# A change to a kernel

A Trainium2 kernel in Tile. Each change is traced through the code before it is run; then its result is given, and at the end why.

## The inputs

The reference program's inputs, by name, type and shape:

~~~text
L0_attn_x: float32 [8, 512, 128]
L0_attn_W_in: float32 [4, 128, 776]
L0_attn_conv_w: float32 [4, 512, 4]
L0_attn_conv_b: float32 [4, 512]
L0_attn_dt_bias: float32 [4, 8]
L0_attn_A_log: float32 [4, 8]
L0_attn_D: float32 [4, 8]
L0_attn_gate_norm_w: float32 [4, 256]
L0_attn_W_out: float32 [4, 256, 128]
L0_attn_block_norm_w: float32 [4, 128]
L0_attn_final_norm_w: float32 [128]
L0_ffn_norm_weight: float32 [128]
L0_ffn_router_w: float32 [8, 128]
L0_ffn_sw1: float32 [128, 512]
L0_ffn_sb1: float32 [512]
L0_ffn_sw2: float32 [512, 128]
L0_ffn_sb2: float32 [128]
L0_ffn_ew1: float32 [8, 128, 512]
L0_ffn_eb1: float32 [8, 512]
L0_ffn_ew2: float32 [8, 512, 128]
L0_ffn_eb2: float32 [8, 128]
L0_c: float32 [8, 128]
L0_wmod: float32 [128, 768]
~~~

## The kernel

This version passes the check below. Parts that the changes do not touch are left out, as marked.

~~~python
from contextlib import ExitStack
import concourse.bass as bass
import concourse.tile as tile
from concourse import mybir
from concourse._compat import with_exitstack
from concourse.masks import make_identity
F32 = mybir.dt.float32
I32 = mybir.dt.int32
AF = mybir.ActivationFunctionType
ALU = mybir.AluOpType
AX = mybir.AxisListType
PSUM = bass.MemoryType.PSUM
P = 128
Q = 128
HD = 32
GROUP = 2
TT = 256
LEAD = 4
LOG1P = (
    0.99999997,
    -0.499994931,
    0.333190968,
    -0.248429818,
    0.191060051,
# ... lines 25 to 57 left out
):
    nc = tc.nc
    B, L, DM = x.shape
    NL, _, NPROJ = W_in.shape
    DI = W_out.shape[1]
    NH = D.shape[1]
    E, _, FH = ew1.shape
    NC = L // Q
    NB = DI // P
    NX = NB + 2
    KT = conv_w.shape[2]
    HB = P // HD
    FK = FH // P
# ... lines 71 to 74 left out
    NT = (2 * T + E * (TT - 1)) // TT
    RW = DM + 2
    const = ctx.enter_context(tc.tile_pool(name="const", bufs=1))
    stay = ctx.enter_context(tc.tile_pool(name="stay", bufs=B // 2))
    small = ctx.enter_context(tc.tile_pool(name="small", bufs=4))
    norm = ctx.enter_context(tc.tile_pool(name="norm", bufs=4))
    into = ctx.enter_context(tc.tile_pool(name="into", bufs=3))
# ... lines 82 to 108 left out
    mhalf = const.tile([P, 2 * NC], F32, name="mhalf")
# ... lines 110 to 112 left out
    scb = const.tile([P, B, P], F32, name="scb")
# ... lines 114 to 145 left out
    def layernorm_mod(xt, scale, shift, ht, name, on_pool):
        st = small.tile([P, NC, 6], F32, tag="st", name=f"st{name}")
        mv = small.tile([P, NC, 2], F32, tag="mv", name=f"mv{name}")
        rs = small.tile([P, NC], F32, tag="rs", name=f"rs{name}")
# ... lines 150 to 175 left out
    def rms_transposed(b, eps, wcol, name, bank, pool, on_pool=False):
        ht = hs[b]
        ss = small.tile([P, NC], F32, tag="ss", name=f"ss{name}")
        squares(ht, ss)
        yield
        rs = small.tile([P, NC], F32, tag="rs", name=f"rr{name}")
        rsqrt(rs, ss, 1.0 / DM, eps)
        yield
        hn = norm.tile([P, NC, DM], F32, tag="hn", name=f"hn{name}")
# ... lines 185 to 190 left out
        pt = bank(f"pt{name}")
# ... lines 192 to 196 left out
    hTs, hp, xp, xs = {}, {}, {}, {}
    G2 = 2 * NC
    fp = ctx.enter_context(tc.tile_pool(name="fp", bufs=1))
    fx = ctx.enter_context(tc.tile_pool(name="fx", bufs=B // 2))
    frow = ctx.enter_context(tc.tile_pool(name="frow", bufs=2))
    f2 = ctx.enter_context(tc.tile_pool(name="f2", bufs=2))
    lists = ctx.enter_context(tc.tile_pool(name="lists", bufs=1, space=bass.MemoryType.DRAM))
    rwT = fp.tile([P, E], F32, name="rwT")
    b1 = fp.tile([P, E1, FK], F32, name="b1")
# ... lines 206 to 211 left out
    taken = [fp.tile([P, E], F32, name="taken0")]
    xg = lists.tile([E * ER + TT, RW], F32, name="xg")
    yg = lists.tile([2 * T + NT * TT, DM], F32, name="yg")
    mods = lists.tile([B, 4, DM], F32, name="mods")
# ... lines 216 to 228 left out
    def prepare_experts(pool):
# ... lines 230 to 232 left out
        mod, mag = (pool.tile([P, NH, Q], F32, tag="dV", name=n)[:, :4, :DM] for n in ("mod", "mag"))
# ... lines 234 to 238 left out
        nc.gpsimd.iota(rank, pattern=[[-1, E]], base=E, channel_multiplier=0, **exact)
        nc.gpsimd.iota(base, pattern=[[ER, E]], base=0, channel_multiplier=0, **exact)
        yield
        nc.vector.tensor_scalar_max(mag[:B, :2, :], mag[:B, :2, :], 0.25)
        for k in range(2):
            nc.vector.scalar_tensor_tensor(
                mod[:B, 3 * k, :], mag[:B, 2 + k, :], -1.0, mag[:B, k, :], ALU.add, ALU.mult
            )
        nc.gpsimd.tensor_sub(below, upto, ident)
        nc.gpsimd.iota(tok, pattern=[[L, 2], [1, NC]], base=0, channel_multiplier=NC, **exact)
# ... lines 249 to 251 left out
        nc.sync.dma_start(mods, mod[:B])
        yield
        with nc.allow_non_contiguous_dma(reason="small parameters, laid out once"):
            nc.sync.dma_start(rwT, router_w.rearrange("e d -> d e"))
            nc.sync.dma_start(b1[:, :E, :], eb1.rearrange("e (k p) -> p e k", p=P))
            nc.sync.dma_start(b1[:, E, :], sb1.rearrange("(k p) -> p k", p=P))
# ... lines 258 to 264 stand in the diff
        for d in dims:
# ... lines 266 to 274 stand in the diff
        for _ in range(3):
            nc.vector.tensor_mul(t, y, y)
            nc.vector.scalar_tensor_tensor(t, t, -0.5, v, ALU.mult, ALU.mult)
            nc.vector.scalar_tensor_tensor(y, t, 1.5, y, ALU.add, ALU.mult)
# ... lines 279 to 297 stand in the diff
        md = []
        for b in seqs:
            md.append(norm.tile([P, NC, DM], F32, tag="hn", name=f"md{b}"))
            nc.sync.dma_start(
                md[-1].rearrange("p k d -> p (k d)"), mods[b].rearrange("k d -> (k d)").partition_broadcast(P)
# ... lines 303 to 315 stand in the diff
        mv = small.tile([P, G2, 2], F32, tag="pmv", name=f"mvF{g}")[:, :n]
        for i in range(len(seqs)):
            yield one("DVE", 1.3), (), None
            st = small.tile([P, NC, 6], F32, tag="st", name=f"stF{g}_{i}")
            for s in range(NC):
# ... lines 321 to 330 stand in the diff
            if j % 2 == 0:
                yield one("ACT", 0.85), (), None
            nc.scalar.activation(
                h[:, j, :], xt[:, j, :], AF.Identity, bias=off[:, j : j + 1], scale=rs[:, j : j + 1]
            )
        for i, t in enumerate(parts):
            for k in (2, 1):
# ... lines 338 to 350 stand in the diff
            if j % 2 == 0:
                yield one("ACT", 0.75), (), None
# ... lines 353 to 366 stand in the diff
                pr[:, j * E : (j + 1) * E],
                hTx[b0 + j // NC][:, j % NC * P : (j % NC + 1) * P],
                rwT,
# ... lines 370 to 372 left out
        def t3(tag):
            return f2.tile([P, G2, E], F32, tag=tag, name=f"{tag}{g}")[:, :n]
        def t2(tag):
            return f2.tile([P, G2], F32, tag=tag, name=f"{tag}{g}")[:, :n]
# ... lines 377 to 382 stand in the diff
        rk = rank.unsqueeze(1).to_broadcast([P, n, E])
        nc.vector.tensor_scalar_add(p, p, 1.0)
        nc.vector.reciprocal(p, p)
# ... lines 386 to 394 left out
        yield one("DVE", 1.8), (), None
        rest = t3("rest")
        nc.vector.scalar_tensor_tensor(rest, oh1, -2.0, p, ALU.mult, ALU.add)
# ... lines 398 to 404 stand in the diff
        while w < n:
            dst = t3(f"sum{w}")
            nc.vector.tensor_copy(dst[:, :w, :], src[:, :w, :])
            nc.vector.tensor_add(dst[:, w:, :], src[:, w:, :], src[:, : n - w, :])
            src, w = dst, 2 * w
# ... lines 410 to 419 stand in the diff
        for c, w in enumerate((m1, m2)):
            nc.vector.tensor_mul(rows[c][:, :, DM], w, den)
        pos = rest
        nc.vector.tensor_add(
            pos, pp[:, :m].rearrange("p (s e) -> p s e", e=E), base.unsqueeze(1).to_broadcast([P, n, E])
        )
        for c, oh in enumerate((oh1, oh2)):
            nc.vector.tensor_mul(oh, oh, pos)
            ix = frow.tile([P, G2], mybir.dt.uint32, tag=f"ix{c}", name=f"ix{c}_{g}")[:, :n]
            at = t2(f"at{c}")
            nc.vector.tensor_reduce(at, oh, AX.X, ALU.add)
            nc.vector.tensor_copy(ix, at)
            for j in range(n):
                scatters.append((g, rows[c][:, j, :], ix[:, j : j + 1]))
    scatters = []
    def send():
        for g, seqs in enumerate(sets):
            for k in range(2 * NC * len(seqs)):
                last = k == 2 * NC * len(seqs) - 1
                yield one("POOL", 1.27), (("sorted", g),), ("sent", g) if last else None
                of, row, ix = scatters.pop(0)
                assert of == g
                scatter(xg, row, ix, "rows")
    def scatter(to, of, ix, group):
        i = nc.gpsimd.indirect_dma_start(
            out=to, out_offset=bass.IndirectOffsetOnAxis(ap=ix, axis=0), in_=of, in_offset=None
        )
        tc.declare_no_dep(i.ins, group=group, reason="the rows that they write are distinct")
        tc.add_to_no_dep_group(group, i.ins)
    front = ctx.enter_context(ExitStack())
    xbp = front.enter_context(tc.tile_pool(name="xbp", bufs=5, side="right"))
    psP = front.enter_context(tc.tile_pool(name="psP", bufs=3, space=PSUM))
    wip = front.enter_context(tc.tile_pool(name="wip", bufs=2, side="right"))
    spare = []
    def pbank(name):
        pool, tag = psP, "p"
        if spare:
            pool, tag = spare[0]
            spare.append(spare.pop(0))
        return pool.tile([P, 512], F32, tag=tag, name=name)
# ... lines 460 to 496 stand in the diff
        ahead = carve("scb", E, ER // TT)
# ... lines 498 to 506 stand in the diff
        )
        c = carve("wm", E)
        nc.vector.tensor_reduce(c, full, AX.X, ALU.add)
        ends = carve("wm", E)
        nc.vector.tensor_copy(ends, c)
        for e in range(1, E):
            nc.vector.tensor_add(ends[:, e : e + 1], ends[:, e - 1 : e], c[:, e : e + 1])
        starts = carve("wm", E)
        nc.vector.tensor_sub(starts, ends, c)
        def wide(v):
            return v.unsqueeze(1).to_broadcast([P, NT, E])
        yield one("DVE", 4.5), (), None
        mine, past = carve("scb", NT, E), carve("wm", NT, E)
# ... lines 520 to 522 left out
        at, ex, row = (carve("wm", NT) for _ in range(3))
        nc.vector.tensor_reduce(ex, past, AX.X, ALU.add)
        nc.vector.tensor_tensor(past, tiles, wide(starts), ALU.subtract)
        nc.vector.tensor_mul(past, past, mine)
        nc.vector.tensor_reduce(at, past, AX.X, ALU.add)
        nc.vector.tensor_scalar_mul(row, ex, float(ER))
        nc.vector.scalar_tensor_tensor(row, at, float(TT), row, ALU.mult, ALU.add)
        nc.vector.tensor_scalar_min(ex, ex, float(E - 1))
        tab["to"] = to = fp.tile([P, 2, NT], mybir.dt.int32, name="to")
        nc.vector.tensor_copy(to[:1, 0, :], ex[:1])
        nc.vector.tensor_copy(to[:1, 1, :], row[:1])
        tab["b1"] = bs = carve("wm", NT, FK)
        for k in range(FK):
            yield one("DVE", 1.1), (), None
            nc.vector.tensor_mul(past, mine, wide(b1[:, :E, k]))
# ... lines 538 to 543 stand in the diff
        for of, lag, serial, gives in streams:
            due.update(gives)
            heads.append(dict(of=of, lag=lag, serial=serial, at=0.0))
            advance(heads[-1])
        while True:
            best = None
# ... lines 550 to 557 stand in the diff
                    best = start + h["lag"], start, h
# ... lines 559 to 565 stand in the diff
            if gives is not None:
                when[gives] = at
                due.discard(gives)
# ... lines 569 to 571 left out
        assert all(h["next"] is None for h in heads)
    with ExitStack() as actx:
        wp = actx.enter_context(tc.tile_pool(name="wp", bufs=2))
        htp = actx.enter_context(tc.tile_pool(name="htp", bufs=4))
        szp = actx.enter_context(tc.tile_pool(name="szp", bufs=4))
        grp = actx.enter_context(tc.tile_pool(name="grp", bufs=3))
        wk = actx.enter_context(tc.tile_pool(name="wk", bufs=2))
        w3 = actx.enter_context(tc.tile_pool(name="w3", bufs=3))
        df = actx.enter_context(tc.tile_pool(name="df", bufs=6))
        rows = actx.enter_context(tc.tile_pool(name="rows", bufs=3, space=bass.MemoryType.DRAM))
        psX = actx.enter_context(tc.tile_pool(name="psX", bufs=1, space=PSUM))
        psY = actx.enter_context(tc.tile_pool(name="psY", bufs=2, space=PSUM))
        psO = actx.enter_context(tc.tile_pool(name="psO", bufs=2, space=PSUM))
        U = NL * B
        NI = U * NC
        n = NC * NH
# ... lines 588 to 594 stand in the diff
            nc.sync.dma_start(Wi[l], W_in[l])
            Wo[l] = wp.tile([P, NB, DM], F32, tag="Wo", name=f"Wo{l}")
# ... lines 597 to 602 left out
        def load_x(b):
            if b % 2 == 0:
                xp[b // 2] = fx.tile([P, 2, NC, DM], F32, tag="x", name=f"x{b}")
                hp[b // 2] = stay.tile([P, 2, NC, DM], F32, tag="h", name=f"h{b}")
            xs[b] = xp[b // 2][:, b % 2]
            nc.sync.dma_start(xs[b], x[b].rearrange("(s p) d -> p s d", p=P))
        def enter(b):
            xt = xs[b]
            yield
            pm = pbank(f"pmA{b}")
            nc.tensor.matmul(pm[:, : 2 * DM], scb[:, b, :], wm[:, : 2 * DM], start=True, stop=True)
            md = into.tile([P, 2, DM], F32, tag="md", name=f"mdA{b}")
# ... lines 615 to 621 left out
        def renorm_squares(u):
            ss[u] = small.tile([P, NC], F32, tag="ss", name=f"ss_{u}")
            squares(hs[u % B], ss[u])
        def renorm_rate(u):
            rss[u] = small.tile([P, NC], F32, tag="rs", name=f"rr_{u}")
            rsqrt(rss[u], ss.pop(u), 1.0 / DM, 1e-5)
        def renorm_scale(u):
            hns[u] = norm.tile([P, NC, DM], F32, tag="hn", name=f"hn_{u}")
            rs = rss.pop(u)
            for s in range(NC):
                nc.scalar.activation(hns[u][:, s, :], hs[u % B][:, s, :], AF.Copy, scale=rs[:, s : s + 1])
        def renorm_turn(u):
            l = u // B + 1
            hn = hns.pop(u)
            pt = pbank(f"pt_{u}")
# ... lines 637 to 645 left out
        def project_z(v, k):
            l = v // B
            pz[v, k] = pbank(f"pz{v}_{k}")
            nc.tensor.matmul(pz[v, k][:, :L], Wi[l][:, k * P : (k + 1) * P], hT[v], start=True, stop=True)
        def conv_first(v, k):
            l = v // B
            if k == 0:
                xbc[v] = xbp.tile([P, NX, L], F32, tag="xbc", name=f"xbc{v}")
            nc.scalar.activation(
# ... lines 655 to 657 left out
                bias=cbias[:, l, k : k + 1],
                scale=cw[:, l, k, KT - 1 : KT],
# ... lines 660 to 670 left out
        def silu(v, half):
            if half == 0:
                sz[v] = szp.tile([P, NB, L], F32, tag="sz", name=f"sz{v}")
            ks = slice(half * NX // 2, (half + 1) * NX // 2)
            nc.scalar.activation(xbc[v][:, ks, :], xbc[v][:, ks, :], AF.Silu)
            nc.scalar.activation(sz[v][:, half, :], pz.pop((v, half))[:, :L], AF.Silu)
# ... lines 677 to 735 left out
        def sums_a(g):
            m = GROUP * n
            a = aa.pop(g)
            pcs[g] = pc = pbank(f"pc{g}")
            nc.tensor.matmul(pc[:, :m], upto, a, start=True, stop=True)
            nc.tensor.matmul(pc[:, m : 2 * m], ones, a, start=True, stop=True)
            nc.tensor.matmul(pc[:m, 2 * m : 2 * m + Q], a, upto, start=True, stop=True)
        def sums_b(g):
            m = GROUP * n
            pc = pcs.pop(g)
            cums[g] = grp.tile([P, m], F32, tag="cum", name=f"cum{g}")
            nc.vector.tensor_copy(cums[g], pc[:, :m])
            edec[g] = ed = grp.tile([P, 2, m], F32, tag="edec", name=f"edec{g}")
            nc.vector.tensor_tensor(ed[:, 0, :], pc[:, m : 2 * m], cums[g], ALU.subtract)
            ct = wk.tile([P, 2, Q], F32, tag="ct", name=f"ct{g}")
            nc.scalar.copy(ct[:m, 0, :], pc[:m, 2 * m : 2 * m + Q])
            nc.scalar.activation(ct[:m, 1, :], pc[:m, 2 * m : 2 * m + Q], AF.Exp)
            nc.scalar.activation(ed[:, 1, :], pc[:, m : 2 * m], AF.Exp)
# ... lines 754 to 759 stand in the diff
            g, bi = divmod(u, GROUP)
            return u, s, g, bi * n + s * NH
        def decay_rows(i):
            u, s, g, h0 = where(i)
            dV[i] = df.tile([P, NH, Q], F32, tag="dV", name=f"dV{i}")
            nc.sync.dma_start(dV[i], crow[g][0, h0 : h0 + NH, :].partition_broadcast(P))
            if s == 1:
                ecum[u] = wk.tile([P, NB, NC - 1, Q], F32, tag="ecum", name=f"ecum{u}")
                for k in range(NB):
                    for j in range(HB):
                        r0 = h0 + k * HB + j
                        nc.sync.dma_start(
# ... lines 772 to 783 stand in the diff
            nc.gpsimd.affine_select(
                out=dV[i],
                in_=dV[i],
                pattern=[[0, NH], [1, Q]],
                compare_op=ALU.is_ge,
                fill=-1e30,
                base=0,
# ... lines 791 to 797 stand in the diff
        def ptx(i):
            if i not in px3:
                px3[i] = psX.tile([P, 512], F32, tag="x", name=f"ptx{i}")
            return px3[i]
        def transposes(i):
            u, s, g, h0 = where(i)
            t = item_slice(i)
            w = DI if s == NC - 1 else DI + P
            pt = ptx(i)
# ... lines 807 to 814 stand in the diff
            w = 2 if s < NC - 1 else 1
            xds[i] = w3.tile([P, 2, NH, HD], F32, tag="xd", name=f"xd{i}")
            nc.gpsimd.tensor_mul(
                xds[i][:, :w],
                xv.unsqueeze(1).to_broadcast([P, w, NH, HD]),
                dts[g][:, :w, h0 : h0 + NH].unsqueeze(3).to_broadcast([P, w, NH, HD]),
            )
        def gram(i):
            u, s, g, h0 = where(i)
            t = item_slice(i)
            pg[i] = ptx(i + 1)[:, DI + P :]
            nc.tensor.matmul(pg[i], xbc[u][:, NB, t], xbc[u][:, NB + 1, t], start=True, stop=True)
        def mix(i):
            Ms[i] = dV.pop(i)
            nc.vector.tensor_mul(Ms[i], Ms[i], pg.pop(i).unsqueeze(1).to_broadcast([P, NH, Q]))
        def state_out(i):
            u, s, g, h0 = where(i)
# ... lines 832 to 853 left out
        def state_decay(i):
            u, s, g, h0 = where(i)
# ... lines 856 to 864 left out
        def state_next(i):
            u, s, g, h0 = where(i)
# ... lines 867 to 875 left out
        def chunk_out(i):
            u, s, g, h0 = where(i)
# ... lines 878 to 899 left out
        def gate(i):
            u, s, g, h0 = where(i)
            gs[i] = wk.tile([P, NB, Q], F32, tag="g", name=f"g{i}")
            nc.vector.tensor_mul(gs[i], py.pop(i)[:, :NB, :], sz[u][:, :, item_slice(i)])
        def square(i):
            sqs[i] = wk.tile([P, NB, Q], F32, tag="sq", name=f"sq{i}")
            nc.scalar.activation(sqs[i], gs[i], AF.Square)
        def project_out(i):
            l = i // NC // B
            g, sq = gs.pop(i), sqs.pop(i)
            c = i % 2
            if c == 0:
                po[i // 2] = psO.tile([P, 512], F32, tag="o", name=f"po{i}")
                last_po[:] = [po[i // 2]]
            pp = po[i // 2]
            for k in range(NB):
                nc.tensor.matmul(
                    pp[:, 2 * DM + c : 2 * DM + c + 1], sq[:, k, :], ones[:, 0:1], start=(k == 0), stop=(k == NB - 1)
                )
            for k in range(NB):
                nc.tensor.matmul(
                    pp[:, c * DM : (c + 1) * DM], g[:, k, :], Wo[l][:, k, :], start=(k == 0), stop=(k == NB - 1)
                )
        def out_scale(i):
# ... lines 924 to 931 stand in the diff
                for c in range(2):
                    b, s = i // NC % B, i % NC - 1 + c
                    nc.vector.scalar_tensor_tensor(
                        hs[b][:, s, :], pp[:, c * DM : (c + 1) * DM], rs[:, c : c + 1], hs[b][:, s, :], ALU.mult, ALU.add
                    )
        def item(i):
            return 0 <= i < NI
        def unit(v):
            return 0 <= v < U
        first = B // GROUP
        stages = (
            ("exp", 4, 5, softplus_exp),
            ("log", 5, None, softplus_log_a),
            ("log", 7, None, softplus_log_b),
            ("sums", 9, 9, sums_a),
            ("rows", 9, 9, sums_b),
# ... lines 948 to 969 left out
        for t in range(-NC * LEAD - EARLY, TAIL):
# ... lines 971 to 1017 left out
            if item(t):
                mix(t)
# ... lines 1020 to 1023 left out
            if item(t - 1):
                gate(t - 1)
                square(t - 1)
            if item(t - 2):
                project_out(t - 2)
            if j == 3 and v + 1 >= B and unit(v + 1):
                project_dt(v + 1, True)
            if item(t + 1):
# ... lines 1032 to 1037 stand in the diff
            if s == 0 and later(u - 2):
                renorm_rate(u - 2)
            if unit(vc):
# ... lines 1041 to 1046 stand in the diff
                px.pop((vc, jc))
            for key in list(gens):
                if not step(gens[key]):
# ... lines 1050 to 1052 left out
            stage("sums", p)
# ... lines 1054 to 1056 left out
            for kind in ("exp", "log", "end", "rows"):
                stage(kind, p)
            if unit(v):
                project_x(v, j)
                conv_first(v, j)
            if j in (1, 2) and unit(v - 1):
# ... lines 1063 to 1070 stand in the diff
                dst = w12[k] if k == 0 else w12[k].rearrange("p (k o) -> p k o", o=DM)
                nc.sync.dma_start(dst, w)
# ... lines 1073 to 1090 stand in the diff
                    lambda: state_out(t),
                    (("xd", t), ("st", t - 1), ("gate", t - 2)),
                    ("py", t),
                )
            if item(t - 1):
                piece(one("PE", 1.1), lambda: chunk_out(t - 1), (("mix", t - 1), ("st", t - 1)), ("out", t - 1))
            if item(t):
                piece(one("POOL", 0.6), lambda: state_decay(t), (("st", t - 1),), ("decay", t))
            if item(t + 1):
                piece(one("POOL", 1.05), lambda: weigh(t + 1), (("xT", t + 1),), ("xd", t + 1))
            if item(t):
                piece(one("DVE", 1.15), lambda: mix(t), (("exp", t), ("gram", t)), ("mix", t))
            if item(t - 3):
                piece(one("DVE", 0.55 * (t % 2 == 0)), lambda: out_add(t - 3), (("rate", t - 3),), ("add", t - 3))
            if item(t):
                piece(
                    one("DVE", 0.43 * (s > 0) + 0.42 * (0 < s < NC - 1)),
                    lambda: state_next(t),
                    (("py", t), ("decay", t)),
# ... lines 1110 to 1130 stand in the diff
                )
# ... lines 1132 to 1165 stand in the diff
            arrange(streams)
    fc = ctx.enter_context(tc.tile_pool(name="fc", bufs=1))
    fh = ctx.enter_context(tc.tile_pool(name="fh", bufs=2))
    fw3 = ctx.enter_context(tc.tile_pool(name="fw3", bufs=4))
    psT = ctx.enter_context(tc.tile_pool(name="psT", bufs=2, space=PSUM))
    psD = ctx.enter_context(tc.tile_pool(name="psD", bufs=3, space=PSUM))
    banks.append(lambda name: psD.tile([P, 512], F32, tag="d", name=name))
    gbs = {}
    fgb = ctx.enter_context(tc.tile_pool(name="fgb", bufs=B))
    def fold(b):
        gbs[b] = fgb.tile([P, DM], F32, tag="gb", name=f"gb{b}")
        nc.sync.dma_start(gbs[b], mods[b, 3].partition_broadcast(P))
        yield
        nc.vector.tensor_add(accs[b], accs[b], b2.unsqueeze(1).to_broadcast([P, NC, DM]))
        yield
        nc.vector.tensor_mul(accs[b], accs[b], gbs[b].unsqueeze(1).to_broadcast([P, NC, DM]))
        yield
        nc.vector.tensor_add(xs[b], xs[b], accs[b])
    xts, w1x, w2x, b2x, rows_in, hds = {}, {}, {}, {}, {}, {}
# ... lines 1185 to 1195 left out
            rows_in[j] = fw3.tile([P, 2, RW], F32, tag="rows", name=f"rows{j}")
            nc.sync.dma_start(rows_in[j], xg[bass.ds(r, TT), :].rearrange("(p s) w -> p s w", s=2))
        return rest
    def turn(j):
        pt = psT.tile([P, 2, P], F32, tag="t", name=f"pt{j}")
# ... lines 1201 to 1204 left out
    def hidden(j):
        hds[j] = hd = fh.tile([P, FK, TT], F32, tag="hd", name=f"hd{j}")
        xt, w1 = xts.pop(j), w1x.pop(j)
        for half in range(2):
            ph = pbank(f"ph{j}_{half}").rearrange("p (k t) -> p k t", t=TT)
# ... lines 1210 to 1212 left out
            for i, k in enumerate(ks):
                bias = tab["b1"][:, j, k : k + 1]
# ... lines 1215 to 1218 left out
    def combine(j):
        hd, w2, rows = hds.pop(j), w2x.pop(j), rows_in.pop(j)
# ... lines 1221 to 1236 left out
    with tc.manual_schedule(engines=ordered):
# ... lines 1238 to 1255 left out
        for b in range(B):
            both = xbp.tile([P, NX, L], F32, tag="xbc", name=f"y{b}") if b % 2 == 0 else both
# ... lines 1258 to 1299 left out
def kernel(**inputs):
# ... lines 1301 to 1307 left out
    for name in _INS:
        a = _np.ascontiguousarray(inputs[name])
        arrays[f"in_{name}_dram"] = a
        args.append(
            nc.dram_tensor(f"in_{name}_dram", a.shape, _mybir.dt.from_np(a.dtype), kind="ExternalInput").ap()
        )
    shape = inputs["L0_attn_x"].shape
    args.append(nc.dram_tensor("out_0_dram", shape, _mybir.dt.float32, kind="ExternalOutput").ap())
# ... lines 1316 to 1319 left out
~~~

## The check

Each version is built for the chip and then run in the instruction-level simulator with its race detector on. The run must end, and the outputs must be finite and agree with the reference within bounds. A version can fail by a data race, a semaphore race, a deadlock, NaN or inf, wrong values, a read of memory that it has not written, or a refusal by the build. The simulator fills memory that was never written with NaN and refuses most reads of bytes that still belong to an earlier tile. Tile gives a tile its slot at its first write; tiles of one tag take their slots in the order in which the code first writes them, while other ready work may be reordered; a deadlock over slots is found when the kernel is built.

## Change 1, to the kernel above

~~~diff
--- before.py
+++ after.py
@@ -258,7 +258,7 @@
         nc.sync.dma_start(b2, sb2.partition_broadcast(P))
         yield
     hTx, banks = {}, []
-    sets = [(b, b + 1) for b in range(0, B - 2, 2)] + [(b,) for b in range(B - 2, B)]
+    sets = [(b, b + 1) for b in range(0, B, 2)]
     scratch = {"scb": scb.rearrange("p b q -> p (b q)"), "wm": wm}
     def carve(name, *dims):
         n = 1
@@ -266,9 +266,12 @@
             n *= d
         v, scratch[name] = scratch[name][:, :n], scratch[name][:, n:]
         return v if len(dims) == 1 else v.rearrange("p (a b) -> p a b", b=dims[1])
-    def power(v, name):
+    def power(v, name, on_pool):
         n = v.shape[1]
         y = small.tile([P, G2], F32, tag="py", name=f"py{name}")[:, :n]
+        if on_pool:
+            nc.gpsimd.tensor_tensor(y, v, mhalf[:, :n], ALU.pow)
+            return y
         t = small.tile([P, G2], F32, tag="pt", name=f"pt{name}")[:, :n]
         nc.vector.tensor_single_scalar(t.bitcast(I32), v.bitcast(I32), 1, ALU.arith_shift_right)
         nc.vector.tensor_scalar(y.bitcast(I32), t.bitcast(I32), -1, 0x5F3759DF, ALU.mult, ALU.add)
@@ -279,19 +282,20 @@
         return y
     def one(engine, cost):
         return ((engine, cost),)
-    def mean_squares(h, eps, name):
+    def mean_squares(h, eps, name, on_pool):
         n = h.shape[1]
         ss = small.tile([P, G2], F32, tag="pss", name=f"pss{name}")[:, :n]
         for j in range(n):
             if j % 2 == 0:
                 yield one("ACT", 0.8), (), None
             nc.scalar.activation(unread, h[:, j, :], AF.Square, accum_out=ss[:, j : j + 1])
-        yield one("DVE", 1.7), (), None
+        yield one("DVE", 0.2), (), None
         v = small.tile([P, G2], F32, tag="pv", name=f"pv{name}")[:, :n]
         nc.vector.tensor_scalar(v, ss, 1.0 / DM, eps, ALU.mult, ALU.add)
-        return power(v, name)
+        yield one("POOL" if on_pool else "DVE", 1.7), (), None
+        return power(v, name, on_pool)
     def rejoin(g):
-        seqs = sets[g]
+        seqs, on_pool = sets[g], g >= 2
         b0, n = seqs[0], len(seqs) * NC
         parts = [slice(i * NC, (i + 1) * NC) for i in range(len(seqs))]
         yield one("SP", 0.1), (("add", (NL - 1) * B * NC + seqs[-1] * NC + NC - 1),), None
@@ -303,13 +307,14 @@
             )
         mine = slice(b0 % 2 * NC, b0 % 2 * NC + n)
         h, xt = (v[b0 // 2].rearrange("p b s d -> p (b s) d")[:, mine] for v in (hp, xp))
-        rs = yield from mean_squares(h, 1e-5, f"F{g}")
+        rs = yield from mean_squares(h, 1e-5, f"F{g}", on_pool)
         for j in range(n):
             if j % 2 == 0:
-                yield one("DVE", 0.8), (), None
-            nc.vector.scalar_tensor_tensor(
-                h[:, j, :], h[:, j, :], rs[:, j : j + 1], md[j // NC][:, 0, :], ALU.mult, ALU.mult
-            )
+                yield one("ACT", 0.75), (), None
+            nc.scalar.activation(h[:, j, :], h[:, j, :], AF.Copy, scale=rs[:, j : j + 1])
+        for i, t in enumerate(parts):
+            yield one("DVE", 0.95), (), None
+            nc.vector.tensor_mul(h[:, t, :], h[:, t, :], md[i][:, 0, :].unsqueeze(1).to_broadcast([P, NC, DM]))
         for t in parts:
             yield one("DVE", 0.75), (), None
             nc.vector.tensor_add(xt[:, t, :], xt[:, t, :], h[:, t, :])
@@ -321,10 +326,12 @@
                 nc.vector.bn_stats(st[:, s, :], xt[:, i * NC + s, :])
             for s in range(NC):
                 nc.vector.bn_aggr(mv[:, i * NC + s, :], st[:, s, :])
-        yield one("DVE", 1.9), (), None
+        yield one("DVE", 0.2), (), None
         v = small.tile([P, G2], F32, tag="pv", name=f"pvL{g}")[:, :n]
         nc.vector.tensor_scalar_add(v, mv[:, :, 1], 1e-5)
-        rs = power(v, f"L{g}")
+        yield one("POOL" if on_pool else "DVE", 1.7), (), None
+        rs = power(v, f"L{g}", on_pool)
+        yield one("DVE", 0.2), (), None
         off = small.tile([P, G2], F32, tag="poff", name=f"off{g}")[:, :n]
         nc.vector.scalar_tensor_tensor(off, mv[:, :, 0], -1.0, rs, ALU.mult, ALU.mult)
         for j in range(n):
@@ -338,13 +345,9 @@
                 yield one("DVE", 0.9), (), None
                 m = md[i][:, k, :].unsqueeze(1).to_broadcast([P, NC, DM])
                 nc.vector.tensor_tensor(h[:, t, :], h[:, t, :], m, ALU.mult if k == 2 else ALU.add)
-        rs = yield from mean_squares(h, 1e-8, f"G{g}")
-        yield one("ACT", 0.4), ((("sent", g - 2),) if n == G2 else ()), None
-        if n == G2:
-            rows = [frow.tile([P, G2, RW], F32, tag=f"row{c}", name=f"row{c}_{g}") for c in range(2)]
-        else:
-            both = xbp.tile([P, NX, L], F32, tag="xbc", name=f"rows{g}").rearrange("p k l -> p (k l)")
-            rows = [both[:, c * n * RW : (c + 1) * n * RW].rearrange("p (j w) -> p j w", w=RW) for c in range(2)]
+        rs = yield from mean_squares(h, 1e-8, f"G{g}", on_pool)
+        yield one("ACT", 0.4), (("sent", g - 2),), None
+        rows = [frow.tile([P, G2, RW], F32, tag=f"row{c}", name=f"row{c}_{g}") for c in range(2)]
         for c in range(2):
             nc.scalar.activation(rows[c][:, :, DM + 1], tok[:, :n], AF.Copy, bias=float(c * T + b0 * L))
         for j in range(n):
@@ -353,14 +356,16 @@
             nc.scalar.activation(rows[0][:, j, :DM], h[:, j, :], AF.Copy, scale=rs[:, j : j + 1])
         for i, b in enumerate(seqs):
             t = parts[i]
-            yield (("PE", 0.5), ("ACT", 0.7)), (), None
+            yield one("PE", 0.5), (), None, ("pt", b), None
             pt = banks[-1](f"ptF{b}")
             for s in range(NC):
                 nc.tensor.transpose(pt[:, s * P : (s + 1) * P], rows[0][:, i * NC + s, :DM], ident)
-            nc.vector.tensor_copy(rows[1][:, t, :DM], rows[0][:, t, :DM])
+            yield one("ACT", 0.7), (), None, None, ("pt", b)
             hTx[b] = h[:, t, :].rearrange("p s d -> p (s d)")
             nc.scalar.activation(hTx[b], pt[:, :L], AF.Copy, scale=nw)
-        yield (("PE", 0.25 * n), ("ACT", 0.25)), (), ("routed", g)
+            yield one("DVE", 0.75), (), None
+            nc.vector.tensor_copy(rows[1][:, t, :DM], rows[0][:, t, :DM])
+        yield one("PE", 0.25 * n), (), ("routed", g), ("pr", g), None
         pr = banks[-1](f"pr{g}")
         for j in range(n):
             nc.tensor.matmul(
@@ -377,6 +382,7 @@
         def wide(col):
             return col.unsqueeze(2).to_broadcast([P, n, E])
         m = n * E
+        yield one("ACT", 0.25), (), None, None, ("pr", g)
         p = t3("prob")
         nc.scalar.activation(p.rearrange("p s e -> p (s e)"), pr[:, :m], AF.Exp, scale=-1.0)
         yield one("DVE", 2.2), (), None
@@ -398,7 +404,7 @@
         m2, oh2 = first_largest(rest, 2)
         mx, before = t3("mx"), t3("before")
         nc.vector.tensor_add(mx, oh1, oh2)
-        yield (("DVE", 2.5), ("PE", 0.5)), ((("taken", g),) if g else ()), ("taken", g + 1)
+        yield one("DVE", 2.5), ((("taken", g),) if g else ()), ("taken", g + 1)
         nc.vector.tensor_copy(before[:, 0, :], taken[g])
         nc.vector.tensor_copy(before[:, 1:, :], mx[:, : n - 1, :])
         src, w = before, 1
@@ -410,10 +416,11 @@
         before = src
         taken.append(fp.tile([P, E], F32, name=f"taken{g + 1}"))
         nc.vector.tensor_add(taken[g + 1], before[:, n - 1, :], mx[:, n - 1, :])
+        yield one("PE", 0.5), (), None, ("pos", g), None
         pp = banks[-1](f"pos{g}")
         nc.tensor.matmul(pp[:, :m], below, mx.rearrange("p s e -> p (s e)"), start=True, stop=False)
         nc.tensor.matmul(pp[:, :m], ones, before.rearrange("p s e -> p (s e)"), start=False, stop=True)
-        yield one("DVE", 2.6), (), ("sorted", g)
+        yield one("DVE", 2.6), (), ("sorted", g), None, ("pos", g)
         den = t2("den")
         nc.vector.scalar_tensor_tensor(den, m1, 1e-6, m2, ALU.add, ALU.add)
         nc.vector.reciprocal(den, den)
@@ -460,37 +467,44 @@
     banks.append(pbank)
     ordered = {*tc.nc.engines} - {mybir.EngineType.Pool}
     accs, w12 = {}, []
-    def shared():
-        hds = {}
-        def first(b):
-            hds[b] = hd = xbp.tile([P, NX, L], F32, tag="xbc", name=f"hds{b}")
-            for k in range(FK):
-                yield (("PE", 0.87), ("ACT", 0.68)), (("routed", home[b]),), ("hidden", b, k)
-                ph = pbank(f"phs{b}_{k}")
+    home = {b: g for g, seqs in enumerate(sets) for b in seqs}
+    hds, phs, pes = {}, {}, {}
+    def shared_products():
+        for b in range(B + 1):
+            for k in range(FK if b < B else 0):
+                yield one("PE", 0.87), (("routed", home[b]),), ("ph", b, k), ("ph", b, k), None
+                phs[b, k] = ph = pbank(f"phs{b}_{k}")
                 nc.tensor.matmul(ph[:, :L], w12[0][:, k * P : (k + 1) * P], hTx[b], start=True, stop=True)
-                nc.scalar.activation(hd[:, k, :], ph[:, :L], AF.Relu, bias=b1[:, E, k : k + 1])
-        def second(b):
-            hd = hds.pop(b)
-            pe = pbank(f"pes{b}")
-            for s in range(NC):
-                last = s == NC - 1
-                yield (("PE", 0.9),) + ((("ACT", 0.6),) if last else ()), (("hidden", b, FK - 1),), None
+            for s in range(NC if b else 0):
+                yield (
+                    one("PE", 0.9),
+                    (("hidden", b - 1),),
+                    ("pe", b - 1) if s == NC - 1 else None,
+                    ("pe", b - 1) if s == 0 else None,
+                    None,
+                )
+                if s == 0:
+                    hd, pes[b - 1] = hds.pop(b - 1), pbank(f"pes{b - 1}")
                 for k in range(FK):
                     nc.tensor.matmul(
-                        pe[:, s * DM : (s + 1) * DM],
+                        pes[b - 1][:, s * DM : (s + 1) * DM],
                         hd[:, k, s * P : (s + 1) * P],
                         w12[1][:, k * P : (k + 1) * P],
                         start=(k == 0),
                         stop=(k == FK - 1),
                     )
-            accs[b] = hp[b // 2][:, b % 2]
-            nc.scalar.copy(accs[b].rearrange("p s d -> p (s d)"), pe)
-        home = {b: g for g, seqs in enumerate(sets) for b in seqs}
+    def shared_copies():
         for b in range(B + 1):
-            if b < B:
-                yield from first(b)
+            for k in range(FK if b < B else 0):
+                yield one("ACT", 0.69), (("ph", b, k),), ("hidden", b) if k == FK - 1 else None, None, ("ph", b, k)
+                if k == 0:
+                    hds[b] = xbp.tile([P, NX, L], F32, tag="xbc", name=f"hds{b}")
+                ph = phs.pop((b, k))
+                nc.scalar.activation(hds[b][:, k, :], ph[:, :L], AF.Relu, bias=b1[:, E, k : k + 1])
             if b:
-                yield from second(b - 1)
+                yield one("ACT", 0.6), (("pe", b - 1),), None, None, ("pe", b - 1)
+                accs[b - 1] = hp[(b - 1) // 2][:, (b - 1) % 2]
+                nc.scalar.copy(accs[b - 1].rearrange("p s d -> p (s d)"), pes.pop(b - 1))
     tab = {}
     def tables():
         yield one("POOL", 1.0), (), None
@@ -498,9 +512,10 @@
         nc.gpsimd.iota(ahead, pattern=[[0, E], [TT, ER // TT]], base=0, channel_multiplier=0, **exact)
         tiles = carve("scb", NT, E)
         nc.gpsimd.iota(tiles, pattern=[[1, NT], [0, E]], base=0, channel_multiplier=0, **exact)
-        yield (("PE", 0.3), ("DVE", 4.0)), (("taken", len(sets)),), None
+        yield one("PE", 0.3), (("taken", len(sets)),), None, "pn", None
         pn = banks[-1]("pn")
         nc.tensor.matmul(pn[:, :E], ones, taken[-1], start=True, stop=True)
+        yield one("DVE", 4.0), (), None, None, "pn"
         full = carve("scb", E, ER // TT)
         nc.vector.tensor_tensor(
             full, pn[:, :E].unsqueeze(2).to_broadcast([P, E, ER // TT]), ahead, ALU.is_gt
@@ -538,6 +553,7 @@
             nc.vector.tensor_reduce(bs[:, :, k], past, AX.X, ALU.add)
     def arrange(streams):
         free, when, due = {}, {}, set()
+        ring, dropped = [], set()
         heads = []
         def advance(h):
             h["next"] = next(h["of"], None)
@@ -550,8 +566,10 @@
             for h in heads:
                 if h["next"] is None:
                     continue
-                chain, needs, _ = h["next"]
+                chain, needs, _, take, _ = (*h["next"], None, None)[:5]
                 if any(k in due for k in needs):
+                    continue
+                if take is not None and len(ring) >= 3 and ring[-3] not in dropped:
                     continue
                 start = max([free.get(chain[0][0], 0.0), h["at"]] + [when.get(k, 0.0) for k in needs])
                 if best is None or start + h["lag"] < best[0]:
@@ -559,7 +577,10 @@
             if best is None:
                 break
             _, at, h = best
-            chain, _, gives = h["next"]
+            chain, _, gives, take, drop = (*h["next"], None, None)[:5]
+            if take is not None:
+                ring.append(take)
+            dropped.add(drop)
             for engine, cost in chain:
                 at = max(at, free.get(engine, 0.0)) + cost
                 free[engine] = at
@@ -588,7 +609,8 @@
         Wi, Wo, dg = {}, {}, {}
         hT, sz, xbc, px, px3, pz = {}, {}, {}, {}, {}, {}
         vs, us, ts, pdt, dts, aa, pcs, cums, edec, crow, ecum = ({} for _ in range(11))
-        ss, rss, hns, last_po = {}, {}, {}, []
+        ss, rss, hns, turned, last_po = {}, {}, {}, {}, []
+        ncum = {}
         dV, Ms, xTs, xds, pg, py, st, gs, sqs, po = ({} for _ in range(10))
         def load_weights(l):
             Wi[l] = wip.tile([P, NPROJ], F32, tag="Wi", name=f"Wi{l}")
@@ -754,6 +776,9 @@
             nc.scalar.activation(ed[:, 0, :], ed[:, 0, :], AF.Exp)
             crow[g] = rows.tile([2, m, Q], F32, tag="crow", name=f"crow{g}")
             nc.sync.dma_start(crow[g].rearrange("k n q -> n k q"), ct[:m])
+            if g >= (U - LEAD) // GROUP:
+                ncum[g] = carve("scb", m)
+                nc.vector.tensor_scalar_mul(ncum[g], cums[g], -1.0)
             nc.gpsimd.tensor_mul(dts[g][:, 1, :], dts[g][:, 0, :], ed[:, 0, :])
         def where(i):
             u, s = divmod(i, NC)
@@ -772,12 +797,15 @@
                             ecum[u][j * HD : (j + 1) * HD, k],
                             crow[g][1, r0 : h0 + n - NH : NH, :].partition_broadcast(HD),
                         )
+        def whole(i):
+            return NH if i < NI - LEAD * NC + 3 else NH // 2
         def decay_diff(i):
             u, s, g, h0 = where(i)
+            w = whole(i)
             nc.gpsimd.tensor_tensor(
-                dV[i],
-                dV[i],
-                cums[g][:, h0 : h0 + NH].unsqueeze(2).to_broadcast([P, NH, Q]),
+                dV[i][:, :w],
+                dV[i][:, :w],
+                cums[g][:, h0 : h0 + w].unsqueeze(2).to_broadcast([P, w, Q]),
                 ALU.subtract,
             )
         def decay_mask(i):
@@ -791,7 +819,11 @@
                 channel_multiplier=-1,
             )
         def decay_exp(i):
-            nc.scalar.activation(dV[i], dV[i], AF.Exp)
+            u, s, g, h0 = where(i)
+            w = whole(i)
+            nc.scalar.activation(dV[i][:, :w], dV[i][:, :w], AF.Exp)
+            for h in range(w, NH):
+                nc.scalar.activation(dV[i][:, h, :], dV[i][:, h, :], AF.Exp, bias=ncum[g][:, h0 + h : h0 + h + 1])
         def item_slice(i):
             s = i % NC
             return slice(s * Q, (s + 1) * Q)
@@ -807,8 +839,11 @@
             px3.pop(i)
             for k in range(w // P):
                 nc.tensor.transpose(pt[:, k * P : (k + 1) * P], xbc[u][:, k, t], ident)
+            turned[i] = pt[:, :w]
+        def transposed(i):
+            pt = turned.pop(i)
             xTs[i] = w3.tile([P, DI + P], F32, tag="xT", name=f"xT{i}")
-            nc.scalar.copy(xTs[i][:, :w], pt[:, :w])
+            nc.scalar.copy(xTs[i][:, : pt.shape[1]], pt)
         def weigh(i):
             u, s, g, h0 = where(i)
             xv = xTs[i][:, :DI].rearrange("p (h d) -> p h d", d=HD)
@@ -924,8 +959,11 @@
             if i % 2:
                 rs = small.tile([P, 2], F32, tag="rg", name=f"rg{i}")
                 nc.vector.tensor_scalar(rs, po[i // 2][:, 2 * DM : 2 * DM + 2], 1.0 / DI, 1e-5, ALU.mult, ALU.add)
+                po[i // 2] = po[i // 2], rs
+        def out_power(i):
+            if i % 2:
+                rs = po[i // 2][1]
                 nc.gpsimd.tensor_tensor(rs, rs, mhalf[:, 0:2], ALU.pow)
-                po[i // 2] = po[i // 2], rs
         def out_add(i):
             if i % 2:
                 pp, rs = po.pop(i // 2)
@@ -1032,6 +1070,7 @@
                 gram(t + 1)
             if item(t + 2):
                 transposes(t + 2)
+                transposed(t + 2)
             if item(t + 3):
                 decay_diff(t + 3)
                 decay_mask(t + 3)
@@ -1041,6 +1080,7 @@
                 conv_tap(vc, jc, 1)
             if item(t - 2):
                 out_scale(t - 2)
+                out_power(t - 2)
             if unit(vc):
                 conv_tap(vc, jc, 2)
                 conv_tap(vc, jc, 3)
@@ -1063,8 +1103,8 @@
                 project_z(v - 1, j - 1)
         last = U - 1
         lanes = {e: [] for e in ("PE", "DVE", "ACT", "POOL")}
-        def piece(chain, fn, needs=(), gives=None):
-            lanes[chain[0][0]].append((chain, needs, gives, fn))
+        def piece(chain, fn, needs=(), gives=None, take=None, drop=None):
+            lanes[chain[0][0]].append((chain, needs, gives, take, drop, fn))
         def expert_weights():
             for k, w in enumerate((sw1, sw2.rearrange("(k p) o -> p k o", p=P))):
                 w12.append(wip.tile([P, NPROJ], F32, tag="Wi", name=f"ws{k}")[:, :FH])
@@ -1073,18 +1113,16 @@
         def taps():
             for d in range(1, KT):
                 conv_tap(last, NX - 1, d)
-        def transposed(i):
-            return (("PE", 0.35), ("ACT", 0.47))
         def tail_slot(t):
             s = t % NC
             if t == TAIL + 3:
-                piece(one("ACT", 2.9), lambda: silu(last, 1), (("pz", 1), ("silu", 0)), ("silu", 1))
+                piece(one("ACT", 2.9), lambda: silu(last, 1), (("pz", 1), ("silu", 0)), ("silu", 1), None, ("pz", 1))
             if item(t + 4):
                 piece(one("ACT", 0.0), lambda: decay_rows(t + 4), (), ("dV", t + 4))
             if item(t + 2):
-                piece(one("ACT", 1.06), lambda: decay_exp(t + 2), (("diff", t + 2),), ("exp", t + 2))
+                piece(one("ACT", 0.53 + 1.57), lambda: decay_exp(t + 2), (("diff", t + 2),), ("exp", t + 2))
             if t == TAIL + 2:
-                piece(one("ACT", 2.9), lambda: silu(last, 0), (("pz", 0), ("taps", 0)), ("silu", 0))
+                piece(one("ACT", 2.9), lambda: silu(last, 0), (("pz", 0), ("taps", 0)), ("silu", 0), None, ("pz", 0))
             if item(t):
                 piece(
                     one("PE", 0.44 * (s > 0) + 0.43 * (s < NC - 1)),
@@ -1110,21 +1148,23 @@
                     ("st", t),
                 )
             if item(t - 1):
-                piece(
-                    (("DVE", 0.42), ("ACT", 0.42)),
-                    lambda: (gate(t - 1), square(t - 1)),
-                    (("out", t - 1),),
-                    ("gate", t - 1),
-                )
+                piece(one("DVE", 0.42), lambda: gate(t - 1), (("out", t - 1),), ("gate", t - 1))
+                piece(one("ACT", 0.42), lambda: square(t - 1), (("gate", t - 1),), ("sq", t - 1))
             if item(t - 2):
-                piece(one("PE", 1.05), lambda: project_out(t - 2), (("gate", t - 2),), ("po", t - 2))
+                piece(one("PE", 1.05), lambda: project_out(t - 2), (("sq", t - 2),), ("po", t - 2))
             if item(t + 1):
                 piece(one("PE", 0.22), lambda: gram(t + 1), (("mix", t),), ("gram", t + 1))
             if item(t + 2):
-                piece(transposed(t + 2), lambda: transposes(t + 2), (("xT", t + 1), ("silu", 1) if t + 2 >= last * NC else ("mix", t)), ("xT", t + 2))
+                piece(
+                    one("PE", 0.35),
+                    lambda: transposes(t + 2),
+                    (("xT", t + 1), ("silu", 1) if t + 2 >= last * NC else ("mix", t)),
+                    ("turn", t + 2),
+                )
+                piece(one("ACT", 0.47), lambda: transposed(t + 2), (("turn", t + 2),), ("xT", t + 2))
             if item(t + 3):
                 piece(
-                    one("POOL", 2.96),
+                    one("POOL", 2.14),
                     lambda: (decay_diff(t + 3), decay_mask(t + 3)),
                     (("dV", t + 3), ("rows", 0) if t + 3 >= (last - 1) * NC else ("exp", t)),
                     ("diff", t + 3),
@@ -1132,34 +1172,33 @@
             if t == TAIL:
                 piece(one("DVE", 2.3), taps, (), ("taps", 0))
             if item(t - 2):
-                piece(
-                    (("DVE", 0.15), ("POOL", 0.7)) if t % 2 else one("DVE", 0.0),
-                    lambda: out_scale(t - 2),
-                    (("po", t - 2),),
-                    ("rate", t - 2),
-                )
+                late = 1 if t % 2 else 0
+                piece(one("DVE", 0.15 * late), lambda: out_scale(t - 2), (("po", t - 2),), ("scale", t - 2))
+                piece(one("POOL", 0.7 * late), lambda: out_power(t - 2), (("scale", t - 2),), ("rate", t - 2))
             if t == TAIL:
                 piece(one("DVE", 0.7), lambda: softplus_end(last // GROUP), (), ("dt", 0))
             if t == TAIL + 1:
-                piece(one("PE", 0.4), lambda: sums_a(last // GROUP), (("dt", 0),), ("sums", 0))
-                piece((("DVE", 0.4), ("ACT", 1.0)), lambda: sums_b(last // GROUP), (("sums", 0),), ("rows", 0))
+                piece(one("PE", 0.4), lambda: sums_a(last // GROUP), (("dt", 0),), ("sums", 0), "pc", None)
+                piece(one("ACT", 1.4), lambda: sums_b(last // GROUP), (("sums", 0),), ("rows", 0), None, "pc")
             if t in (TAIL + 1, TAIL + 2):
                 k = t - TAIL - 1
-                piece(one("PE", 0.86), lambda: project_z(last, k), (), ("pz", k))
+                piece(one("PE", 0.86), lambda: project_z(last, k), (), ("pz", k), ("pz", k), None)
             if t == TAIL + 4:
                 piece(one("ACT", 0.0), expert_weights, (("pz", 1),), ("weights", 0))
         def lane(pieces):
-            for chain, needs, _, fn in pieces:
-                yield chain, needs, _
+            for *head, fn in pieces:
+                yield tuple(head)
                 fn()
         for t in range(TAIL, NI + 4):
             tail_slot(t)
         streams = [(lane(v), 0.0, False, [x[2] for x in v if x[2]]) for v in lanes.values()]
         for g in range(len(sets)):
             gives = [("routed", g), ("taken", g + 1), ("sorted", g)]
-            streams.append((rejoin(g), 1.0 + 0.2 * g, True, gives))
-        streams.append((send(), 1.3, False, [("sent", g) for g in range(len(sets))]))
-        streams.append((shared(), 2.0, False, [("hidden", b, k) for b in range(B) for k in range(FK)]))
+            streams.append((rejoin(g), 0.3 + 0.1 * g, True, gives))
+        streams.append((send(), 1.0, False, [("sent", g) for g in range(len(sets))]))
+        streams.append((shared_products(), 1.0, False, [(k, b) for k in ("pe",) for b in range(B)]))
+        streams[-1][3].extend(("ph", b, k) for b in range(B) for k in range(FK))
+        streams.append((shared_copies(), 0.6, False, [("hidden", b) for b in range(B)]))
         streams.append((tables(), 0.5, True, []))
         fixed.close()
         with tc.manual_schedule(engines=ordered):
~~~

### Trace

1. Hunks in order.
- `sets`: all pairs. Touches row tags and the tail's stream count.
- `power`, `mean_squares`: optional `pow` on GpSimd; tags `py`, `pss`, `pv`.
- `rejoin`: scaling moves to ScalarE, steps are split and carry take/drop keys; `frow` replaces the `xbc` borrow; PSUM tiles `pt`, `pr`, `pos`.
- `shared` becomes `shared_products` and `shared_copies`; `ph`, `pe`, `hds`.
- `tables`: `pn` split. `arrange`: `ring` and `dropped`.
- `sums_b`: `ncum` carved from `scb`. `decay_diff`/`decay_exp`: half the heads subtract through the activation bias.
- `transposes`/`transposed`, `out_scale`/`out_power`, `gate`/`square` split; lane pieces and lags redone.

2. Sizes. `pg[i] = ptx(i + 1)[:, DI + P:]` holds 128 columns of 512, so DI = 256, NB = 2, NH = 8. `j == 3` and a 512-column `pes` fit NC = 4, DM = 128, so m = GROUP*NC*NH = 64. T and ER are in lines left out.

3. `power(v, name, on_pool)`: `nc.gpsimd.tensor_tensor(y, v, mhalf[:, :n], ALU.pow)`. `mhalf` is [P, 2*NC] and n = 2*NC at most. y, v and `mhalf` are all SBUF; the Trainium skill's PSUM page bars GpSimd from PSUM only. `out_scale` already used the same op with `mhalf[:, 0:2]`. v is written by VectorE before the yield. Closed.

4. Scaling. Old: h*rs*md in one instruction. New: `AF.Copy, scale=rs[:, j : j + 1]`, then `tensor_mul` by `md[i][:, 0, :]` broadcast over each part. Index i selects the same sequence that `j // NC` did. Same product.

5. Rows. `("sent", g - 2)` for g = 0, 1 names keys never in `due`, so it is no block; for g = 2 it waits until the scatters of g = 0 are emitted, and `frow` has two buffers per tag. `rows[1]` is now copied after `rows[0]` is scaled and before `scatters.append`. Closed.

6. `ncum`. Does every item that uses it have it? `whole(i)` returns 4 from i = NI - 13. Its unit is U - 4, so g is (U - 4)//2, exactly where `if g >= (U - LEAD) // GROUP` starts. Index `h0 + h` is the one `cums[g]` uses. `affine_select` still covers all NH rows, so masked entries are -1e30 plus a finite bias, and exp gives 0; unmasked entries are crow - cum as before. Diff and exp both call `whole(i)`, so they agree. Closed.

7. Does `scb` have room? Its shape is B*128 columns. New use is 2*64 = 128, beside `ahead`, `tiles`, `full`, `mine`. With B = 8, E = 8 and T = 4096, NT = (8192 + 2040)//256 = 39: `tiles` and `mine` take 312 each, and `ahead` and `full` take 128 each if ER = 4096, or 136 if ER = 4352. Totals 1008 or 1024 of 1024. The values of T and ER are assumed since the lines are left out, so the total is not settled. The earlier reader of `scb`, `enter`, belongs to the start of the first layer; the carving waits for the last groups.

8. Arity in `arrange`. `(*h["next"], None, None)[:5]` gives five for both three- and five-tuples. `lane` yields `tuple(head)` of five, and `x[2]` is still `gives`. Closed.

9. PSUM ring. `psP` has bufs=3. A take needs `ring[-3] not in dropped` false, so the fourth tile is opened only when the reader of the first has been chosen. Does each drop step hold the last read? `pt`: the `activation` after the ACT yield. `pr`: the `AF.Exp`. `pos`: the `tensor_add` after the DVE 2.6 yield. `pn`: the `ALU.is_gt`. `ph` and `pe`: the two copies. `pz`: `silu`. `pc`: `sums_b`. All correct.

10. Can the ring stall its own drop? `shared_products` emits ph(b,0..), then pe(b-1) needing `("hidden", b - 1)`; `shared_copies` consumes in that same order. `pe` takes once at s = 0 and later s steps take nothing. On the PE lane pc, pz0, pz1 come in order; `silu(last, 0)` waits on pz0, taps and the ACT pieces before it, none of which needs pz1. Closed.

11. `sums_b` moves from the DVE lane to the ACT lane at TAIL+1. Its rows are needed by diffs of items from (last-1)*NC and by `decay_rows` of the same items. `decay_rows` is in the same ACT lane, and if TAIL is NI - 16 (as `whole` suggests) it reaches that group at TAIL+4. Order holds.

12. The riskiest split: `psX` has one buffer, and `gram(t+1)` opens `ptx(t+2)` while `transposed(t+1)` must still read `ptx(t+1)`. `gram` needs only `("mix", t)`. Can it be emitted before that read, and deadlock? PE order in slot t is `state_out`, `chunk_out`, `project_out(t - 2)`, `gram(t + 1)`. `project_out(t-2)` needs `("sq", t - 2)`, and on the ACT lane `square(t-2)` directly precedes `transposed(t+1)`. So at gram's emission the read is done or is the ACT lane's next piece, with its own need `turn` already given.

13. A cycle then needs another ACT instruction, dependent on PE work after `gram`, to be emitted before that read. Such a rival starts no earlier than `free["ACT"]` and after gram's end, plus a lag of at least 0.3. The lane piece has lag 0 and a start of max(free ACT, turn), which is smaller. `if best is None or start + h["lag"] < best[0]` picks the lane piece. Closed.

14. `gate`/`square`: `wk` has bufs=2. `gate(t-1)` needs `chunk_out(t-1)`, which on PE follows `project_out(t-3)`, the last reader of the slot. `out_power` reads `po[i // 2][1]`, set by `out_scale` just before through `("scale", t - 2)`; `out_add` waits on `rate`. Closed.

15. Shared slots. `hds` takes `xbc` slots of units U-5 on; ScalarE would stall if one were opened long before that unit's last reads. Each waits for `("routed", home[b])`, which comes after a long serial chain (roughly 35 µs by the costs), while the tail slots run about 4 µs. `md` has four `hn` slots for two live groups; group 2 starts only after `("add", ...)` of its units, when nearly all `decay_rows` are emitted. Heavier ACT work makes both margins less certain, yet no printed line closes a cycle.

16. Weighing: arithmetic, ring and single-buffer handoffs close on printed lines. The riskiest access is `gram` on the one-slot bank, closed by `project_out` needing `sq` and by lane lag 0. What remains open is scratch room and emission order in the tail; a deadlock would be the first failure to expect. Forecast: the version passes.

Verdict before the run: it passes the check (chance of passing: 72 in 100).

### Result

The version deadlocked.

~~~text
DeadlockException: Deadlock detected!
Tile md4_8733 (needed by I-8734, InstDMACopy from kernel.py::305) is waiting for a slot of tag 'hn' of pool 'norm' (bufs=4); all of that tag's slots are held by md0_8115, md1_8117, md2_8283, md3_8285.
If the tiles on a line above must be live at the same time, raise bufs= for their tag or give some of them another tag.
  line 1355, in kernel: with _tile.TileContext(nc) as tc:
~~~

## Trying a fix

The DMA I-8734 needs a slot for `md4`; `md0` to `md3`, from groups 0 and 1, hold all four `hn` slots. Step 15 assumed group 0 finished, but `rejoin(2)` waits only for an `add`. The change slows group 0: before its last `md` read it now needs 4 × (0.8 + 0.75 + 0.85) = 9.6 of ACT cost with NC = 4, while each tail item takes 2.10 + 0.42 + 0.47 there. The SP queue stops at `md4`; a `decay_rows` DMA behind it likely feeds a `mix` ahead of `md0`'s last reader on DVE. The loads of group g must be emitted after the final `md` read of group g - 2. A key supplies exactly that; other lags or costs would only shift the order.

~~~diff
--- before.py
+++ after.py
@@ -299,5 +299,5 @@
         b0, n = seqs[0], len(seqs) * NC
         parts = [slice(i * NC, (i + 1) * NC) for i in range(len(seqs))]
-        yield one("SP", 0.1), (("add", (NL - 1) * B * NC + seqs[-1] * NC + NC - 1),), None
+        yield one("SP", 0.1), (("add", (NL - 1) * B * NC + seqs[-1] * NC + NC - 1), ("mods", g - 2)), None
         md = []
         for b in seqs:
@@ -343,5 +343,5 @@
         for i, t in enumerate(parts):
             for k in (2, 1):
-                yield one("DVE", 0.9), (), None
+                yield one("DVE", 0.9), (), ("mods", g) if k == 1 and i == len(parts) - 1 else None
                 m = md[i][:, k, :].unsqueeze(1).to_broadcast([P, NC, DM])
                 nc.vector.tensor_tensor(h[:, t, :], h[:, t, :], m, ALU.mult if k == 2 else ALU.add)
@@ -1194,5 +1194,5 @@
         streams = [(lane(v), 0.0, False, [x[2] for x in v if x[2]]) for v in lanes.values()]
         for g in range(len(sets)):
-            gives = [("routed", g), ("taken", g + 1), ("sorted", g)]
+            gives = [("mods", g), ("routed", g), ("taken", g + 1), ("sorted", g)]
             streams.append((rejoin(g), 0.3 + 0.1 * g, True, gives))
         streams.append((send(), 1.0, False, [("sent", g) for g in range(len(sets))]))
~~~

`arrange` emits a step's code before another stream can use the key it gives, so `md4` follows the last reads of `md0` and `md1`; at most two groups hold two `hn` slots each. Groups 0 and 1 name keys never in `due`, and no group waits for a later one, so the new need closes no cycle. No space is added. The emission order of the later groups moves, and a second slot fault or a wrong value may have been hidden. Chance of passing: 75 in 100.

The patched version passed the check.

The pass confirms that ordering group 2's loads behind group 0's last `md` reads removes the deadlock, though the patched version was not run on a chip. It does not show the `decay_rows` edge, which the try inferred, calling it likely. The patch cures the fault and keeps the change. It orders slightly more than the slot of `md4` asks: `md4` also waits for the reads of `md1`. That `arrange` emits a step's code before another stream can use its key rests on lines 569 to 571, which are left out. A larger `bufs` for `norm` is another place, not tried.

## Why change 1 failed

The deciding rule comes from the stated check: a tile takes its slot at its first write, and tiles of one tag take theirs in code order. `arrange` counts PSUM tiles in `ring`, but not `hn` slots. The earlier version had the same four slots and no such need either; what protected it was likely only the emission order under its costs and lags (1.0 + 0.2g, now 0.3 + 0.1g).

On a chip. The build stops while the instructions are being ordered, so no program exists and nothing reaches a chip.

The trace in hindsight. Step 15 reached the place and, though it called the margin less certain, let it pass: "group 2 starts only after `("add", ...)` of its units, when nearly all `decay_rows` are emitted". Nearly all is not all. Its "two live groups" was false: the message shows the load of group 2 asking for a slot while groups 0 and 1 held all four. `out_add(t - 3)` and `decay_rows(t + 4)` share a slot, so the add of item i comes beside the rows of item i + 7. With eight sequences and NC = 4, eight items follow that add, so by slot order about one call of `decay_rows` is still to come. The step also did not ask where group 0's last `md` read stands in the emission order.

The same step let the `xbc` slots go on figures of 35 and 4 µs that it did not derive. The passing run shows no fault there in this order. Step 7 left its total unsettled. Step 11's value of `TAIL` was a guess.

To carry over. When a change alters costs, lags or stream splits in a hand-made emission order, check for each slot-limited tag that the last reads of the tile whose slot is taken can finish without anything queued behind the new tile's first write. A key or the order within a lane, direct or through other steps, that emits those reads first ensures it. A time margin in the cost model does not.
